# A change to a kernel

A Trainium2 kernel in raw Bass. Each change is traced through the code before it is run; then its result is given, and at the end why.

## The kernel

This version passes the check below. Parts that the changes do not touch are left out, as marked.

~~~python
from contextlib import ExitStack
import concourse.bass as bass
from concourse import mybir
ALU = mybir.AluOpType
ACT = mybir.ActivationFunctionType
F32 = mybir.dt.float32
F16 = mybir.dt.float16
BF16 = mybir.dt.bfloat16
I32 = mybir.dt.int32
AX = mybir.AxisListType
RMAX = bass.bass_isa.ReduceOp.max
P = 128
def divisor(n):
    return max(d for d in range(1, P + 1) if n % d == 0)
def reached(t, least):
    return not isinstance(t, int) or t >= least
def within(t, end):
    return not isinstance(t, int) or t < end
# ... lines 19 to 21 left out
def gps_layer(nc, x, src, dst, W1, b1, W2, b2, W_qkv, b_qkv, W_mo, b_mo,
              W_fx, b_fx, W_x, b_x, W_sl, b_sl, W_q, W_k, W_v, W_fo, b_fo, temp, out):
    N, C = x.shape
    E = src.shape[0]
    NT = P
    T = -(-N // NT)
    LAST = N - (T - 1) * NT
    NODES = T * NT
    WIN = 2
    CAP = P
    SUPER = 8
    WPS = SUPER // WIN
    SCAP = 384
    GW = 112
    G = NODES // SUPER // GW
    WPT = NT // WIN
    NW = T * WPT
# ... lines 39 to 41 left out
    UW = 4
# ... lines 43 to 51 left out
    SH = 2048.0
# ... lines 53 to 62 left out
    src_dram = nc.dram_tensor("src_scratch", (E + CAP,), I32, kind="Internal").ap()
    with ExitStack() as life:
        def sb(name, shape, dt=F32):
            return life.enter_context(nc.sbuf_tensor(name, shape, dt))
        def sem(name):
            return life.enter_context(nc.semaphore(name))
        def carve(region):
# ... lines 70 to 90 left out
        key_lo = sb("key_lo", [P, NW], F16)
        key_hi = sb("key_hi", [P, NW], F16)
        at = sb("at", [P, 2, T * P], F16)
        ident = sb("ident", [P, P])
# ... lines 95 to 99 left out
        dinv = sb("dinv", [P, T])
        dsc = sb("dsc", [P, T])
        dun = sb("dun", [P, T])
# ... lines 103 to 108 left out
        ps = life.enter_context(nc.psum_tensor("ps", [P, 8, 512], F32))
        at_f32 = at[:, :, :].rearrange("p a b -> p (a b)").bitcast(F32)
        big_f = big[:, :, :].rearrange("p a b -> p (a b)")
        hs_f32 = hs[:, :, :].rearrange("p a b -> p (a b)").bitcast(F32)
        hs2 = big_f[:, 0:T * C].bitcast(F16).rearrange("p (t c) -> p t c", c=2 * C)
# ... lines 114 to 117 left out
        take = carve(at_f32)
        wqk = take([P, CB, 2 * C])
        bqk = take([P, 2 * C])
        bvw = take([P, C])
# ... lines 122 to 134 stand in the diff
            rbase = take([GW, G])
            ridx_f = take([GW, G])
            ridx = take([GW, G], I32)
            cnt = take([GW, G])
            lo_f = take([GW, G])
            lo = take([GW, G], I32)
            cut = take([GW, G, SUPER + 1])
            sums = take([GW, G, SUPER + 1])
# ... lines 143 to 152 stand in the diff
            dl = take([GW, G, SCAP])
# ... lines 154 to 166 stand in the diff
            junk_a = take([GW, 2, SCAP])
            take = carve(hs_f32)
# ... lines 169 to 183 left out
            bpart = take([1, 3, 2 * C], BF16)
# ... lines 185 to 197 stand in the diff
            NWL = 15
# ... lines 199 to 201 left out
            def _(sp):
                with nc.allow_non_contiguous_dma(reason="every 125th edge, columns of small biases"):
                    sp.dma_start(heads.rearrange("p (c o) -> p c o", o=1),
                                 dst.rearrange("(p c l) -> p c l", c=HC, l=ROWL)[:, :, 0:1]).then_inc(head_loaded, 16)
                    sp.dma_start(src_dram[0:E].rearrange("(a n) -> a n", n=E // 15),
                                 src.rearrange("(a n) -> a n", n=E // 15)).then_inc(src_padded, 16)
                    sp.wait_ge(zeros_ready, 2)
                    sp.dma_start(src_dram[E:E + CAP].rearrange("(a n) -> a n", a=1), pad).then_inc(src_padded, 16)
# ... lines 210 to 222 left out
                    for to, of in loads:
                        sp.dma_start(to, of).then_inc(weights_loaded, 16)
# ... lines 225 to 234 left out
            def _(pool):
                nc.gpsimd.memset(ident[:, :], 0.0).then_inc(ident_sem, 1)
# ... lines 237 to 247 left out
                nc.gpsimd.affine_select(out=ident[:, :], in_=ident[:, :], compare_op=ALU.not_equal, fill=1.0,
                                        base=0, pattern=[[-1, P]], channel_multiplier=1).then_inc(ident_sem, 1)
                pool.wait_ge(ridx_ready, 1)
                for g in range(G):
                    pool.indirect_dma_start(
                        out=rowd[:, g, :], out_offset=None, in_=dst.rearrange("(r l) -> r l", l=ROWL),
                        in_offset=bass.IndirectOffsetOnAxis(ap=ridx[:, g:g + 1], axis=0)).then_inc(row_gathered, 16)
                pool.wait_ge(row_gathered, 16 * G)
                pool.wait_ge(lo_ready, 1)
                for g in range(G):
                    pool.indirect_dma_start(
# ... lines 259 to 272 stand in the diff
            def _(dve):
                steps = [0]
                def step(ins):
                    steps[0] += 1
                    ins.then_inc(dve_step, 1)
                    dve.wait_ge(dve_step, steps[0])
                v = nc.vector
                v.memset(ones[:, :], 1.0)
                v.memset(ones16, 1.0)
                v.memset(ones3, 1.0)
                v.memset(degT[:, :], 0.0)
# ... lines 284 to 293 left out
                v.tensor_copy(ident16[:, :], ident[:, :]).then_inc(ident_sem, 1)
                dve.wait_ge(rows_counted, 1)
                step(v.tensor_scalar(ridx_f, ps[0:GW, 0, 0:G], -1.0, 0.0, ALU.add, ALU.max))
                v.tensor_copy(ridx, ridx_f).then_inc(ridx_ready, 1)
# ... lines 298 to 303 left out
                v.tensor_copy(bvb, bv2.rearrange("p (b o) -> p b o", o=1).to_broadcast([P, CB, P])).then_inc(spread_ready, 1)
# ... lines 305 to 319 left out
                dve.wait_ge(row_gathered, 16 * G)
# ... lines 321 to 326 left out
                v.tensor_copy(lo, lo_f).then_inc(lo_ready, 1)
# ... lines 328 to 339 left out
                dve.wait_ge(dst_gathered, 16 * G)
                for g in range(G):
                    v.tensor_scalar(dl[:, g, :], dstg[:, g, :], wfirst[:, g:g + 1], None, ALU.subtract).then_inc(dl_ready, 1)
                    dve.wait_ge(dl_ready, g + 1)
                    for j in range(CUTS_V):
# ... lines 345 to 347 left out
                        v.tensor_scalar(junk[:, n % 2, :], dl[:, g, :], float(j), 0.0, ALU.is_lt, ALU.add,
# ... lines 349 to 351 left out
                step(v.tensor_scalar(cut[:, :, CUTS_V:], sums[:, :, CUTS_V:], -0.5, 0.5 * SCAP, ALU.mult, ALU.add))
                v.tensor_tensor(deg, cut[:, :, 1:], cut[:, :, 0:SUPER], ALU.subtract).then_inc(deg_made, 1)
# ... lines 354 to 379 stand in the diff
                v.tensor_scalar(flag[0:1, :], ps[0:1, 0, 0:1], float(E), None, ALU.not_equal)
            @block.tensor
            def _(pe):
# ... lines 383 to 391 left out
                mm.then_inc(rows_counted, 1)
# ... lines 393 to 415 left out
                for c in range(HB):
                    for i in range(CB):
                        t.matmul(ps[:, 6 + i, c * P:(c + 1) * P], lhsT=wxT[:, c, i, :], rhs=bdsl, start=True, stop=True)
# ... lines 419 to 433 stand in the diff
                t.matmul(ps[0:1, 0, 0:1], lhsT=small[0:GW, 0:1], rhs=ones[0:GW, 0:1], start=True, stop=True).then_inc(deg_turned, 1)
            @block.scalar
            def _(act):
                a = nc.scalar
                act.wait_ge(wt_turned, 1)
                a.copy(wvT.rearrange("p a b c -> p (a b c)"), ps[:, 1, :]).then_inc(wt_stored, 1)
                act.wait_ge(wt_turned, 2)
                a.copy(wxT.rearrange("p a b c -> p (a b c)"), ps[:, 2:4, :].rearrange("p a b -> p (a b)")).then_inc(wt_stored, 1)
                act.wait_ge(wprod, 1)
                a.copy(wvo.rearrange("p a b -> p (a b)"), ps[:, 4, :]).then_inc(wprod_used, 1)
                for g in range(G):
                    act.wait_ge(dl_ready, g + 1)
                    for j in range(CUTS_V, SUPER + 1):
                        n = g * (SUPER + 1 - CUTS_V) + j - CUTS_V
                        if n >= 2:
# ... lines 449 to 459 stand in the diff
            with ExitStack() as stage:
                take = carve(big_f)
                ids = take([ROWL, 1], I32)
# ... lines 463 to 473 left out
                def _(sp):
                    def load(r):
                        if reached(r, 1):
                            sp.wait_ge(g_copied, r)
                        sp.dma_start(ids, dst.rearrange("(r l o) -> r l o", l=ROWL, o=1)[bass.ds(r, 1)]
                                     .rearrange("r l o -> (r l) o")).then_inc(g_loaded, 16)
                    load(0)
                    with sp.Fori(1, ROWS) as r:
                        load(r)
                @block.gpsimd
                def _(pool):
                    nc.gpsimd.iota(iota_t, [[1, T]], base=0, channel_multiplier=0, allow_small_or_imprecise_dtypes=True)
                    nc.gpsimd.iota(iota_p, [[1, NT]], base=0, channel_multiplier=0,
                                   allow_small_or_imprecise_dtypes=True).then_inc(g_iotas, 1)
                @block.vector
                def _(dve):
                    v = nc.vector
                    dve.wait_ge(g_iotas, 1)
                    def hots(r):
# ... lines 493 to 495 left out
                        v.tensor_scalar(tile_id, ids_f, 1.0 / NT, 0.5 / NT - 0.5, ALU.mult, ALU.add).then_inc(g_step, 1)
# ... lines 497 to 510 left out
                def _(act):
                    act.wait_ge(g_counted, ROWS)
                    nc.scalar.copy(degT[0:NT, :], ps[0:NT, 1, 0:T])
                @block.tensor
                def _(pe):
                    def count(r):
                        pe.wait_ge(g_hot, r + 1)
                        nc.tensor.matmul(ps[0:NT, 1, 0:T], lhsT=hot_place, rhs=hot_tile, start=False, stop=False,
                                         skip_group_check=True).then_inc(g_counted, 1)
                    pe.wait_ge(g_hot, 1)
                    nc.tensor.matmul(ps[0:NT, 1, 0:T], lhsT=zeros[0:ROWL, 0:NT], rhs=hot_tile, start=True, stop=False,
                                     skip_group_check=True)
                    count(0)
                    with pe.Fori(1, ROWS) as r:
                        count(r)
        general = nc.values_load(flag[0:1, 0:1], min_val=0, max_val=1)
# ... lines 527 to 547 stand in the diff
            q2t_now = take([P, RING, CB, NT])
            qk2 = take([P, RING, 2 * C])
# ... lines 550 to 555 left out
            rstd = take([P, RING])
            sums = take([P, RING, 2])
# ... lines 558 to 563 stand in the diff
            qk_ready, sq_ready, recip_ready = sem("qk_ready"), sem("sq_ready"), sem("recip_ready")
            k4_ready, k2n_ready, kx_done = sem("k4_ready"), sem("k2n_ready"), sem("kx_done")
# ... lines 566 to 569 left out
            block = stage.enter_context(nc.Block())
            @block.sync
            def _(sp):
                def tile(t, b, u):
                    if within(t, T):
                        if reached(t, RING):
                            sp.wait_ge(xn_ready, t - RING + 1)
                        sp.dma_start(x_in[0:rows(t), b, :], x[bass.ds(t * NT, rows(t)), :]).then_inc(x_loaded[b], 16)
# ... lines 578 to 582 left out
                    if reached(t, 6):
                        sp.wait_ge(q2T_stored, t - 5)
                        sp.dma_start(xT_dram[bass.ds(t - 6, 1), :, CB * NT:2 * CB * NT].rearrange("t p n -> (t p) n"),
# ... lines 586 to 591 left out
            @block.vector
            def _(dve):
# ... lines 594 to 599 stand in the diff
                    dve.wait_ge(ln_step, 2 * t + 1)
                    v.memset(rstd[0:rows(t), b:b + 1], 0.0)
                    v.bn_aggr(mv[0:rows(t), b, :], st[0:rows(t), b, :]).then_inc(ln_step, 1)
                def norm(t, b):
                    dve.wait_ge(std_ready, t + 1)
                    v.reciprocal(rstd[0:rows(t), b:b + 1], rstd[0:rows(t), b:b + 1]).then_inc(rstd_ready, 1)
# ... lines 606 to 608 left out
                    v.tensor_scalar(xn[0:rows(t), b, 0:C], x_in[0:rows(t), b, :], mv[0:rows(t), b, 0:1], rstd[0:rows(t), b:b + 1],
                                    ALU.subtract, ALU.mult).then_inc(xn_ready, 1)
                    dve.wait_ge(xn_ready, t + 1)
                    v.tensor_scalar(hs[0:rows(t), bass.ds(t, 1), 0:C].rearrange("p o c -> p (o c)"), xn[0:rows(t), b, 0:C],
                                    dsc[0:rows(t), bass.ds(t, 1)], None, ALU.mult).then_inc(hi_ready, 1)
# ... lines 614 to 619 left out
                def over_sums(t, b):
# ... lines 621 to 625 left out
                    v.reciprocal(rqk[0:rows(t), b, :], rqk[0:rows(t), b, :]).then_inc(recip_ready, 1)
                    dve.wait_ge(recip_ready, 2 * t + 2)
                    v.tensor_scalar(k2n[0:rows(t), b, :], qk2[0:rows(t), b, C:2 * C], rqk[0:rows(t), b, 1:2], None,
                                    ALU.mult).then_inc(k2n_ready, 1)
                def over_norm(t, b):
# ... lines 631 to 633 left out
                    v.reciprocal(fq[0:rows(t), b:b + 1], fq[0:rows(t), b:b + 1]).then_inc(fq_step, 1)
                    dve.wait_ge(fq_step, 3 * t + 2)
                    v.tensor_tensor(fq[0:rows(t), b:b + 1], fq[0:rows(t), b:b + 1], rqk[0:rows(t), b, 0:1], ALU.mult).then_inc(fq_step, 1)
                    dve.wait_ge(fq_step, 3 * t + 3)
                    v.tensor_scalar(qk2[0:rows(t), b, 0:C], qk2[0:rows(t), b, 0:C], fq[0:rows(t), b:b + 1], None,
                                    ALU.mult).then_inc(q2f_ready, 1)
                def tile(t, b, u):
                    if reached(t, -1) and within(t, T - 1):
                        norm(t + 1, (b + 1) % RING)
                    if within(t, T - 2):
                        stats(t + 2, *shifted_slot(b, u, 2, RING))
                    if reached(t, 2):
                        over_norm(t - 2, (b - 2) % RING)
                    if reached(t, 1) and within(t, T + 1):
# ... lines 648 to 661 stand in the diff
                    mm.then_inc(xn_turned, 1)
                def project(t, b):
# ... lines 664 to 666 left out
                    te.matmul(ps[0:rows(t), 1 + b % 2, :], lhsT=ones3[:, 0:rows(t)], rhs=brow, start=True, stop=False)
                    for c in range(CB):
                        mm = te.matmul(ps[0:rows(t), 1 + b % 2, :], lhsT=xt_now[:, b, c, 0:rows(t)], rhs=wqk[:, c, :],
                                       start=False, stop=(c == CB - 1))
                    mm.then_inc(qk_ready, 1)
                def gather(t, b):
                    pe.wait_ge(k2n_ready, t + 1)
                    for c in range(CB):
                        mm = te.matmul(ps[:, 4 + c, 0:C + 2], lhsT=k2n[0:rows(t), b, c * P:(c + 1) * P],
# ... lines 676 to 679 left out
                        pe.wait_ge(q2T_stored, t - 1)
                    for c in range(CB):
                        mm = te.transpose(ps[:, 6 + b % 2, c * NT:c * NT + rows(t)],
                                          qk2[0:rows(t), b, c * P:(c + 1) * P], ident[0:rows(t), 0:rows(t)])
                    mm.then_inc(q2_turned, 1)
                def tile(t, b, u):
                    if reached(t, 0) and within(t, T):
                        project(t, b)
                    if within(t, T - 1):
                        turn(t + 1, (b + 1) % RING)
                    if reached(t, 2):
                        gather(t - 2, (b - 2) % RING)
                for c in range(CB):
                    te.matmul(ps[:, 4 + c, 0:C + 3], lhsT=zeros[:, :], rhs=wqk[:, 0, 0:C + 3], start=True, stop=False,
                              skip_group_check=True)
                pipeline(tile, T, RING, lead=1, lag=2)
                pe.wait_ge(k4_added, T)
                for c in range(CB):
                    te.matmul(ps[:, 4 + c, C + 2:C + 3], lhsT=k4_sum[:, c * P:(c + 1) * P], rhs=ones[:, 0:1],
                              start=False, stop=False, skip_group_check=True)
            @block.gpsimd
            def _(pool):
# ... lines 702 to 708 stand in the diff
                    g.tensor_tensor(k4_sum[0:rows(t), :], k4_sum[0:rows(t), :], k4[0:rows(t), b, :], ALU.add).then_inc(k4_added, 1)
                pipeline(tile, T, RING)
            @block.scalar
            def _(act):
                a = nc.scalar
                def std(t, b):
                    act.wait_ge(ln_step, 2 * t + 2)
                    a.activation(rstd[0:rows(t), b:b + 1], mv[0:rows(t), b, 1:2], ACT.Sqrt, bias=eps[0:rows(t), 0:1]).then_inc(std_ready, 1)
                def keep(t, b, u):
                    act.wait_ge(xn_turned, t + 1)
# ... lines 719 to 731 left out
                def norms(t, b):
# ... lines 733 to 736 left out
                    a.activation(nq[0:rows(t), b:b + 1], nq[0:rows(t), b:b + 1], ACT.Sqrt).then_inc(nq_root, 1)
# ... lines 738 to 740 left out
                def turned(t, b, u):
                    act.wait_ge(q2_turned, t + 1)
                    if reached(t, RING):
# ... lines 744 to 750 stand in the diff
                        std(t + 2, (b + 2) % RING)
                    if reached(t, -1) and within(t, T - 1):
# ... lines 753 to 758 stand in the diff
        with ExitStack() as stage:
            take = carve(big_f)
# ... lines 761 to 772 left out
            def _(pool):
                pool.wait_ge(split_step, 2)
                nc.gpsimd.partition_all_reduce(small[:, 11:13], small[:, 9:11], P, RMAX).then_inc(split_step, 1)
            @block.scalar
            def _(act):
                nc.scalar.activation(square, w1[:, :, :].rearrange("p a b -> p (a b)"), ACT.Square,
                                     accum_out=small[:, 10:11]).then_inc(split_step, 1)
                act.wait_ge(split_step, 3)
                nc.scalar.activation(small[:, 15:16], small[:, 12:13], ACT.Sqrt, scale=float(C * P)).then_inc(split_step, 1)
                act.wait_ge(sums_kept, 1)
                nc.scalar.activation(rn, kx[:, :, C + 2], ACT.Sqrt).then_inc(rn_step, 1)
            @block.vector
            def _(dve):
# ... lines 786 to 792 left out
                v.reciprocal(rn, rn).then_inc(rn_step, 1)
                dve.wait_ge(rn_step, 3)
                v.tensor_scalar(rn, rn, float(N) ** -0.5, None, ALU.mult).then_inc(rn_step, 1)
# ... lines 796 to 803 left out
                v.tensor_scalar(small[:, 18:20].bitcast(I32), small[:, 14:16].bitcast(I32), EXPONENT, EXPONENT,
                                ALU.bitwise_and, ALU.bitwise_xor).then_inc(split_step, 1)
                dve.wait_ge(split_step, 6)
                v.tensor_scalar(small[:, 20:22], small[:, 16:18], 2.0 ** -14, None, ALU.mult)
                v.tensor_scalar(small[:, 22:24], small[:, 18:20], 2.0 ** 13, None, ALU.mult).then_inc(split_step, 1)
# ... lines 809 to 811 left out
                v.tensor_scalar(wscaled, wlog_f, small[:, 22:23], None, ALU.mult).then_inc(split_step, 1)
# ... lines 813 to 820 left out
                for c in range(CB):
                    v.scalar_tensor_tensor(out=mp[:, c, :], in0=bvw, scalar=kx[:, c, C:C + 1],
                                           in1=ps[:, 1, c * C:(c + 1) * C], op0=ALU.mult, op1=ALU.add).then_inc(m_kept, 1)
# ... lines 824 to 827 left out
            def _(pe):
                te = nc.tensor
# ... lines 830 to 844 left out
        def stream(call, region, turned_of, residual, weights, bias, to):
# ... lines 846 to 848 left out
            with ExitStack() as stage:
# ... lines 850 to 855 left out
                def _(sp):
                    def tile(t, b, u):
                        if reached(t, NB):
                            sp.wait_ge(s_ready, t - NB + 1 + past)
                        sp.dma_start(turned_in[:, b, :], turned_of(t)).then_inc(s_loaded[b], 16)
                        sp.dma_start(rows_in[0:rows(t), b, :], residual[bass.ds(t * NT, rows(t)), :]).then_inc(s_loaded[b], 16)
                    pipeline(tile, T, NB)
                @block.gpsimd
                def _(pool):
                    def tile(t, b, u):
                        pool.wait_ge(s_loaded[b], 32 * u + 32 + 32 * past_in(b))
                        nc.gpsimd.tensor_tensor(rows_in[0:rows(t), b, :], rows_in[0:rows(t), b, :], bias[0:rows(t), :],
                                                ALU.add).then_inc(s_biased, 1)
                    pipeline(tile, T, NB)
                @block.tensor
                def _(pe):
                    def tile(t, b, u):
                        pe.wait_ge(s_loaded[b], 32 * u + 32 + 32 * past_in(b))
                        if reached(t, NB):
                            pe.wait_ge(s_ready, t - NB + 1 + past)
                        for i, w in enumerate(weights):
                            mm = nc.tensor.matmul(ps[0:rows(t), b, 0:C], lhsT=turned_in[:, b, i * NT:i * NT + rows(t)], rhs=w,
                                                  start=(i == 0), stop=(i == len(weights) - 1))
                        mm.then_inc(s_mixed, 1)
                    pipeline(tile, T, NB)
                @block.vector
                def _(dve):
                    def tile(t, b, u):
                        dve.wait_ge(s_mixed, t + 1 + past)
                        dve.wait_ge(s_biased, t + 1 + past)
                        if reached(t, NB):
                            dve.wait_ge(s_out[b], 16 * (u + past_in(b)))
                        nc.vector.tensor_tensor(res[0:rows(t), b, :], ps[0:rows(t), b, 0:C], rows_in[0:rows(t), b, :],
                                                ALU.add).then_inc(s_ready, 1)
                    pipeline(tile, T, NB)
                @block.scalar
                def _(act):
                    def tile(t, b, u):
                        act.wait_ge(s_ready, t + 1 + past)
                        act.dma_start(to[bass.ds(t * NT, rows(t)), :], res[0:rows(t), b, :]).then_inc(s_out[b], 16)
                    pipeline(tile, T, NB)
                    for b in range(NB):
                        act.wait_ge(s_out[b], 16 * (len(range(b, T, NB)) + past_in(b)))
# ... lines 899 to 905 left out
        def sum_edges(layer, halves, scratch, un):
# ... lines 907 to 910 left out
                def _(dve):
                    nc.vector.tensor_tensor(acc[0:NT], halves[0:NT, :, 0:C], halves[0:NT, :, C:2 * C], ALU.add)
                    nc.vector.memset(key_lo[:, :], 0.0).then_inc(e_wide, 1)
                @block.scalar
                def _(act):
                    act.wait_ge(e_wide, layer + 1)
                @block.gpsimd
                def _(pool):
                    pool.wait_ge(e_wide, layer + 1)
                @block.tensor
                def _(pe):
                    pe.wait_ge(e_wide, layer + 1)
                @block.sync
                def _(sp):
                    sp.wait_ge(e_wide, layer + 1)
            with ExitStack() as stage:
# ... lines 927 to 937 left out
                def _(sp):
                    sp.dma_start(h_dram.rearrange("(t p) c -> p t c", p=NT), acc[0:NT]).then_inc(e_stored, 16)
                    def load(r):
                        if reached(r, 1):
                            sp.wait_ge(e_multiplied, r * BATCHES + steps_before)
                        for to, of, s in ((src_ids, src, e_src), (dst_ids, dst, e_dst_ids)):
                            sp.dma_start(to, of.rearrange("(r l o) -> r l o", l=ROWL, o=1)[bass.ds(r, 1)]
                                         .rearrange("r l o -> (r l) o")).then_inc(s, 16)
                    load(0)
                    with sp.Fori(1, ROWS) as r:
                        load(r)
                @block.scalar
                def _(act):
                    with act.Fori(0, ROWS) as r:
                        act.wait_ge(e_dst_ids, 16 * r + 16 + 16 * rows_before)
                        nc.scalar.copy(dst_f, dst_ids).then_inc(e_dst, 1)
                @block.gpsimd
                def _(pool):
                    nc.gpsimd.iota(nodes, [[1, NODES]], base=0, channel_multiplier=0,
                                   allow_small_or_imprecise_dtypes=True).then_inc(e_nodes, 1)
                    pool.wait_ge(e_stored, 16 * layer + 16)
                    nc.gpsimd.memset(turn, 0.0).then_inc(e_turn, 1)
                    with pool.Fori(0, ROWS) as r:
                        pool.wait_ge(e_turn, r + 1 + rows_before + layer)
                        pool.wait_ge(e_src, 16 * r + 16 + 16 * rows_before)
                        nc.gpsimd.tensor_tensor(turn, turn, turn, ALU.add).then_inc(e_turn, 1)
                        pool.indirect_dma_start(
                            out=msg, out_offset=None, in_=h_dram,
                            in_offset=bass.IndirectOffsetOnAxis(ap=src_ids[:, 0:1], axis=0)).then_inc(e_gathered, 16)
# ... lines 967 to 984 left out
                def _(pe):
                    with pe.Fori(0, ROWS) as r:
                        with pe.Fori(0, BATCHES) as m:
                            pe.wait_ge(e_gathered, 16 * r + 16 + 16 * rows_before)
                            pe.wait_ge(e_hot, r * BATCHES + m + 1 + steps_before)
                            for h in range(BATCH):
                                mm = nc.tensor.matmul(ps[0:NT, h // 2, (h % 2) * C:(h % 2 + 1) * C],
                                                      lhsT=hot[:, h * NT:(h + 1) * NT], rhs=msg, start=True, stop=True)
                            mm.then_inc(e_multiplied, 1)
            with ExitStack() as stage:
# ... lines 995 to 997 left out
                def _(pool):
                    pool.wait_ge(e_scale, s0 + 1)
                    nc.gpsimd.partition_all_reduce(small[:, 3:4], small[:, 2:3], P, RMAX).then_inc(e_scale, 1)
                @block.scalar
                def _(act):
                    act.wait_ge(e_scale, s0 + 5)
                    nc.scalar.activation(halves[0:NT, :, 0:C], acc[0:NT], ACT.Identity,
                                         scale=small[0:NT, 7:8]).then_inc(e_scale, 1)
                @block.vector
                def _(dve):
# ... lines 1008 to 1014 left out
                    v.tensor_scalar(small[:, 6:7].bitcast(I32), small[:, 4:5].bitcast(I32), EXPONENT, EXPONENT,
                                    ALU.bitwise_and, ALU.bitwise_xor).then_inc(e_scale, 1)
                    dve.wait_ge(e_scale, s0 + 4)
                    v.tensor_scalar(small[:, 7:8], small[:, 6:7], 2.0 ** 13, None, ALU.mult)
                    v.tensor_scalar(small[:, 8:9], small[:, 5:6], 2.0 ** -14, None, ALU.mult).then_inc(e_scale, 1)
# ... lines 1020 to 1026 left out
        RING = 4
        BANKS = (0, 1, 6, 7)
        ALONE = 8
        with ExitStack() as stage:
# ... lines 1031 to 1034 left out
            iota_lo = take([P, P, 2], F16)
# ... lines 1036 to 1047 left out
            block = stage.enter_context(nc.Block())
            @block.gpsimd
# ... lines 1050 to 1056 stand in the diff
                    for ready, cols in ((t * UNITS + UNITS - 1, slice(0, last)), (t * UNITS + UNITS, slice(last, NT))):
                        pool.wait_ge(at_stored, ready)
                        block_t = at[:, b, bass.ds(t * P + cols.start, cols.stop - cols.start)]
                        g.tensor_tensor(block_t, block_t, ident16[:, cols], ALU.add).then_inc(looped, 1)
                def lower(t, b):
                    pool.wait_ge(z_ready, t + 1)
                    g.tensor_tensor(hs2[0:NT, bass.ds(t, 1), C:2 * C].rearrange("p t c -> p (t c)"), zs[0:NT, b, :],
                                    hs2[0:NT, bass.ds(t, 1), 0:C].rearrange("p t c -> p (t c)"),
# ... lines 1065 to 1072 left out
            def _(dve):
# ... lines 1074 to 1090 left out
                def bias(t, b):
# ... lines 1092 to 1094 left out
                    v.scalar_tensor_tensor(out=zb[0:NT, b, :], in0=ps[0:NT, 5, b * C:(b + 1) * C],
                                           scalar=dun[0:NT, bass.ds(t, 1)], in1=b1b[0:NT, :],
                                           op0=ALU.mult, op1=ALU.add).then_inc(zb_ready, 1)
# ... lines 1098 to 1107 left out
            def _(pe):
                te = nc.tensor
# ... lines 1110 to 1156 left out
            def _(act):
                a = nc.scalar
                def store(t, m, b, u):
# ... lines 1160 to 1163 left out
                    to = at[:, b, :].rearrange("p (k d) -> p k d", d=P)[:, :, m * UW * WIN:(m + 1) * UW * WIN]
# ... lines 1165 to 1167 left out
                def lows(t, b):
# ... lines 1169 to 1171 left out
                    a.copy(low[0:NT, b, :], ps[0:NT, 2 + b, C:2 * C]).then_inc(low_ready, 1)
                def keep(t, b):
# ... lines 1174 to 1176 left out
                    a.copy(aggT[:, b].rearrange("p a b -> p (a b)"), ps[:, 4, b * CB * NT:(b + 1) * CB * NT]).then_inc(aggT_ready, 1)
# ... lines 1178 to 1196 left out
            def _(sp):
                def tile(t, b, u):
                    sp.wait_ge(looped, 2 * t + 2)
                    sp.dma_start(at_dram[bass.ds(t, 1)].rearrange("t p n -> (t p) n"), at[:, b, :]).then_inc(at_out[b], 16)
                pipeline(tile, T, 2)
                for b in range(2):
                    sp.wait_ge(at_out[b], 16 * len(range(b, T, 2)))
        with nc.If(general == 1):
            sum_edges(1, hs2, hs_f32, dun2)
        take = carve(key_lo[:, :].bitcast(F32))
# ... lines 1207 to 1209 left out
        take = carve(key_hi[:, :].bitcast(F32))
        w2 = take([P, CB, C])
        b2b = take([P, C])
        take = carve(hs_f32)
# ... lines 1214 to 1216 left out
        take = carve(final_rest)
# ... lines 1218 to 1239 left out
        with ExitStack() as stage:
# ... lines 1241 to 1287 left out
            def _(pe):
                te = nc.tensor
# ... lines 1290 to 1488 left out
        with ExitStack() as stage:
# ... lines 1490 to 1492 left out
            def _(pe):
                te = nc.tensor
# ... lines 1495 to 1554 left out
            def _(dve):
# ... lines 1556 to 1558 left out
                def step(ins):
                    n[0] += 1
                    ins.then_inc(own, 1)
                    dve.wait_ge(own, n[0])
# ... lines 1563 to 1619 left out
~~~

## The check

Each version is built for the chip and then run in the instruction-level simulator with its race detector on. The run must end, and the outputs must be finite and agree with the reference within bounds. A version can fail by a data race, a semaphore race, a deadlock, NaN or inf, wrong values, a read of memory that it has not written, or a refusal by the build. The simulator fills memory that was never written with NaN and refuses most reads of bytes that still belong to an earlier tile. The race detector takes semaphore waits and drains, with what follows from them, as order. Queue order serves between TensorE's matmuls and transposes, except in the row-tile case below; on another engine it does not order a compute instruction's write after an earlier compute instruction's read, whatever the distance. It also counts as data races, when nothing orders them, two engines on one PSUM bank and 32-partition quadrant, reads included; two matmuls from different row tiles of one tiling mode into one bank and quadrant; and two Pool instructions in which different Q7 cores both read or both write the same 16 partitions, the cores being counted from each operand's start partition. A wait on an engine's compute instruction covers its earlier compute instructions. Most reads of SBUF or PSUM bytes last written under another tensor's name are refused, padding included.

## Change 1, to the kernel above

~~~diff
--- before.py
+++ after.py
@@ -122,13 +122,22 @@
         brow = take([3, 2 * C], BF16)
         ones3 = take([3, P], BF16)
         AT_USED = 2 * CB * C + 2 * C + C + C + P // 2
+        KEYS_AT = 12800
+        src_padded = sem("src_padded")
+        gathered = [sem(f"gathered{r}") for r in range(3)]
         ones = sb("ones", [P, 2])
         zeros = sb("zeros", [P, P])
         degT = sb("degT", [P, T])
         flag = sb("flag", [P, 1], I32)
         ident_sem = sem("ident_sem")
         with ExitStack() as stage:
-            take = carve(big_f)
+            take = carve(big_f[:, KEYS_AT:])
+            slot = take([GW, CAP])
+            wlo = take([GW, G, WPS], I32)
+            many = take([GW, G, WPS])
+            first = take([GW, G, WPS])
+            second = take([GW, G, WPS, CAP])
+            take = carve(big_f[:, 0:KEYS_AT])
             heads = take([HP, HC], I32)
             heads_f = take([HP, HC])
             wfirst = take([GW, G])
@@ -143,10 +152,7 @@
             below = take([GW, SUPER + 1])
             deg = take([GW, G, SUPER])
             wlo_f = take([GW, G, WPS])
-            wlo = take([GW, G, WPS], I32)
-            many = take([GW, G, WPS])
             some = take([GW, G, WPS])
-            slot = take([GW, CAP])
             degr = take([T, NT])
             ones16 = take([P, 2], F16)
             pad = take([1, CAP], I32)
@@ -154,13 +160,6 @@
             dstg = take([GW, G, SCAP], I32)
             w_lo = take([HP, G * GW])
             past = take([HP, HC, G * GW], F16)
-            take = carve(big_f[:, 2 * T * C - 6 * G * WPS * CAP:])
-            srcg = take([GW, G * WPS, CAP], I32)
-            tile_of = take([GW, G * WPS, CAP], I32)
-            src_lo = take([GW, G * WPS, CAP], I32)
-            held = take([GW, G * WPS, CAP])
-            keyl = take([GW, G * WPS, CAP])
-            keyh = take([GW, G * WPS, CAP])
             take = carve(at_f32[:, AT_USED:])
             rowd = take([GW, G, ROWL], I32)
             junk = take([GW, 2, SCAP])
@@ -185,13 +184,12 @@
             brest = take([1, 2, 2 * C])
             head_loaded, weights_loaded = sem("head_loaded"), sem("weights_loaded")
             iotas_ready, zeros_ready, past_ready = sem("iotas_ready"), sem("zeros_ready"), sem("past_ready")
-            rows_counted, ridx_ready, row_gathered = sem("rows_counted"), sem("ridx_ready"), sem("row_gathered")
-            lo_ready, src_gathered, dst_gathered = sem("lo_ready"), sem("src_gathered"), sem("dst_gathered")
-            keys_made, keys_turned, keys_stored = sem("keys_made"), sem("keys_turned"), sem("keys_stored")
+            rows_counted, ridx_ready = sem("rows_counted"), sem("ridx_ready")
+            lo_ready = sem("lo_ready")
+            row_gathered, dst_gathered = gathered[0], gathered[1]
             deg_ready, deg_stored, deg_loaded = sem("deg_ready"), sem("deg_stored"), sem("deg_loaded")
             deg_turned, wt_turned, wt_stored = sem("deg_turned"), sem("wt_turned"), sem("wt_stored")
             wprod, wprod_used, dve_step = sem("wprod"), sem("wprod_used"), sem("dve_step")
-            src_padded, cut_ready = sem("src_padded"), sem("cut_ready")
             deg_counted, act_counted, bias_split, bias_moved = sem("deg_counted"), sem("act_counted"), sem("bias_split"), sem("bias_moved")
             spread_ready = sem("spread_ready")
             block = stage.enter_context(nc.Block())
@@ -259,14 +257,6 @@
                         out=dstg[:, g, :], out_offset=None, in_=dst.rearrange("(e a) -> e a", a=1),
                         in_offset=bass.IndirectOffsetOnAxis(ap=lo[:, g:g + 1], axis=0)).then_inc(dst_gathered, 16)
                 pool.wait_ge(dst_gathered, 16 * G)
-                pool.wait_ge(cut_ready, 1)
-                pool.wait_ge(src_padded, 32)
-                for n in range(G * WPS):
-                    pool.indirect_dma_start(
-                        out=srcg[:, n, :], out_offset=None, in_=src_dram.rearrange("(e a) -> e a", a=1),
-                        in_offset=bass.IndirectOffsetOnAxis(ap=wlo[:, n // WPS, n % WPS:n % WPS + 1], axis=0)
-                    ).then_inc(src_gathered, 16)
-                pool.wait_ge(src_gathered, 16 * G * WPS)
                 pool.wait_ge(wprod_used, 2)
                 nc.gpsimd.memset(hs_f32[96:P, (T - 1) * C:T * C], 0.0)
             @block.vector
@@ -354,26 +344,16 @@
                 ends = cut[:, :, 0:SUPER].rearrange("p g (w j) -> p g w j", j=WIN)[:, :, :, 0]
                 step(v.tensor_tensor(wlo_f, ends, lo_f.rearrange("p (g o) -> p g o", o=1).to_broadcast([GW, G, WPS]),
                                      ALU.add))
-                v.tensor_copy(wlo, wlo_f).then_inc(cut_ready, 1)
+                v.tensor_copy(wlo, wlo_f)
                 dve.wait_ge(deg_made, 1)
                 pairs = deg.rearrange("p g (w j) -> p g w j", j=WIN)
                 step(v.tensor_tensor(many, pairs[:, :, :, 0], pairs[:, :, :, 1], ALU.add))
                 step(v.tensor_scalar(some, many, float(CAP), None, ALU.min))
                 v.tensor_reduce(small[0:GW, 0:1], some.rearrange("p g w -> p (g w)"), AX.X, ALU.add).then_inc(deg_ready, 1)
-                def over(y):
-                    return y.rearrange("p (w o) -> p w o", o=1).to_broadcast([GW, G * WPS, CAP])
-                slots = slot.rearrange("p (o s) -> p o s", o=1).to_broadcast([GW, G * WPS, CAP])
-                step(v.tensor_tensor(held, slots, over(many.rearrange("p g w -> p (g w)")), ALU.is_lt))
-                step(v.tensor_copy(some, pairs[:, :, :, 0]))
-                dve.wait_ge(src_gathered, 16 * G * WPS)
-                step(v.tensor_scalar(src_lo, srcg, P - 1, None, ALU.bitwise_and))
-                v.scalar_tensor_tensor(out=keyl, in0=src_lo, scalar=1.0, in1=held, op0=ALU.add, op1=ALU.mult
-                                       ).then_inc(keys_made, 1)
-                step(v.tensor_scalar(tile_of, srcg, 7, None, ALU.logical_shift_right))
-                dve.wait_ge(keys_made, 1)
-                step(v.tensor_tensor(held, slots, over(some.rearrange("p g w -> p (g w)")), ALU.is_ge))
-                v.scalar_tensor_tensor(out=keyh, in0=tile_of, scalar=float(WIN), in1=held, op0=ALU.mult, op1=ALU.add
-                                       ).then_inc(keys_made, 1)
+                step(v.tensor_copy(first, pairs[:, :, :, 0]))
+                v.tensor_tensor(second.rearrange("p g w s -> p (g w) s"),
+                                slot.rearrange("p (o s) -> p o s", o=1).to_broadcast([GW, G * WPS, CAP]),
+                                first.rearrange("p g (w o) -> p (g w) o", o=1).to_broadcast([GW, G * WPS, CAP]), ALU.is_ge)
                 dve.wait_ge(deg_turned, 1)
                 v.tensor_copy(degT[0:NT, :], ps[0:NT, 5, 0:T])
                 dve.wait_ge(deg_turned, 2)
@@ -419,15 +399,6 @@
                     mm = t.matmul(ps[:, 5, c * P:(c + 1) * P], lhsT=bxb[:, c, :], rhs=bdsl, start=True, stop=True)
                 mm.then_inc(wprod, 1)
                 pe.wait_ge(wprod_used, 2)
-                for n in range(2 * G):
-                    keys = keyl if n < G else keyh
-                    pe.wait_ge(keys_made, 1 if n < G else 2)
-                    if n >= 4:
-                        pe.wait_ge(keys_stored, n - 3)
-                    for j in range(WPS):
-                        mm = t.transpose(ps[:, 1 + n % 4, j * GW:(j + 1) * GW],
-                                         keys[:, n % G * WPS + j, :], ident[0:GW, 0:GW])
-                    mm.then_inc(keys_turned, 1)
                 pe.wait_ge(deg_loaded, 16)
                 t.transpose(ps[0:NT, 5, 0:T], degr, ident[0:T, 0:T]).then_inc(deg_turned, 1)
                 pe.wait_ge(deg_ready, 1)
@@ -449,11 +420,6 @@
                             act.wait_ge(act_counted, n - 1)
                         a.activation(junk_a[:, n % 2, :], dl[:, g, :], ACT.Sign, bias=below[:, j:j + 1],
                                      accum_out=sums[:, g, j:j + 1]).then_inc(act_counted, 1)
-                for n in range(2 * G):
-                    act.wait_ge(keys_turned, n + 1)
-                    keys, g = (key_lo if n < G else key_hi), n % G
-                    a.copy(keys[:, g * GW * WPS:(g + 1) * GW * WPS].rearrange("p (w j) -> p j w", j=WPS),
-                           ps[:, 1 + n % 4, 0:WPS * GW].rearrange("p (j w) -> p j w", w=GW)).then_inc(keys_stored, 1)
         def shifted_slot(b, u, n, ring):
             return (b + n) % ring, u + (b + n) // ring
         def count_degrees():
@@ -527,21 +493,22 @@
         with nc.If(general == 1):
             count_degrees()
         with ExitStack() as stage:
+            RING = 4
             deg_root, dinv_ready = sem("deg_root"), sem("dinv_ready")
-            block = stage.enter_context(nc.Block())
-            @block.scalar
-            def _(act):
-                nc.scalar.activation(dinv[:, :], degT[:, :], ACT.Sqrt, bias=ones[:, 0:1]).then_inc(deg_root, 1)
-            @block.vector
-            def _(dve):
-                dve.wait_ge(deg_root, 1)
-                nc.vector.reciprocal(dinv[:, :], dinv[:, :]).then_inc(dinv_ready, 1)
-                dve.wait_ge(dinv_ready, 1)
-                nc.vector.tensor_scalar(dsc[:, :], dinv[:, :], SH, None, ALU.mult)
-                nc.vector.tensor_scalar(dun[:, :], dinv[:, :], 1.0 / SH, None, ALU.mult)
-        with ExitStack() as stage:
-            RING = 4
-            take = carve(big_f)
+            parts_made, keys_made = sem("parts_made"), sem("keys_made")
+            keys_stored, keyl_ready = sem("keys_stored"), sem("keyl_ready")
+            take = carve(big_f[:, KEYS_AT:])
+            slot = take([GW, CAP])
+            wlo = take([GW, G, WPS], I32)
+            many = take([GW, G, WPS])
+            first = take([GW, G, WPS])
+            second = take([GW, G, WPS, CAP])
+            srcg = take([GW, G, WPS, CAP], I32)
+            beyond = take([GW, WPS, CAP])
+            src_lo = take([GW, 2, WPS, CAP], I32)
+            keyl = take([GW, 2, WPS, CAP])
+            keyh = take([GW, 2, WPS, CAP])
+            take = carve(big_f[:, 0:KEYS_AT])
             x_in = take([P, RING, C])
             xn = take([P, RING, C + 2])
             xt_now = take([P, RING, CB, NT])
@@ -558,6 +525,10 @@
             rqk = take([P, RING, 2])
             nq = take([P, RING])
             fq = take([P, RING])
+            before_sources = (16 * G, 16 * G, 0)
+            KEYS_LAG, KEYS_TURN = 10, 13
+            KEY_PARTS = 4 * G
+            assert KEYS_TURN + KEY_PARTS < T and WPS == 4
             x_loaded = [sem(f"x_loaded{b}") for b in range(RING)]
             x_out, q_out = [sem(f"x_out{b}") for b in range(RING)], [sem(f"q_out{b}") for b in range(RING)]
             xn_ready, xn_turned, xnT_stored = sem("xn_ready"), sem("xn_turned"), sem("xnT_stored")
@@ -594,6 +565,29 @@
                 v = nc.vector
                 v.memset(xn[:, :, C:C + 2], 1.0).then_inc(zeroed, 1)
                 dve.wait_ge(zeroed, 1)
+                dve.wait_ge(deg_root, 1)
+                v.reciprocal(dinv[:, :], dinv[:, :]).then_inc(dinv_ready, 1)
+                dve.wait_ge(dinv_ready, 1)
+                v.tensor_scalar(dsc[:, :], dinv[:, :], SH, None, ALU.mult)
+                v.tensor_scalar(dun[:, :], dinv[:, :], 1.0 / SH, None, ALU.mult).then_inc(dinv_ready, 1)
+                dve.wait_ge(dinv_ready, 2)
+                def edge_keys(g):
+                    r = g % 2
+                    dve.wait_ge(gathered[g % 3], before_sources[g % 3] + 16 * WPS * (g // 3 + 1))
+                    if g >= 2:
+                        dve.wait_ge(keyl_ready, g - 1)
+                        dve.wait_ge(xn_turned, KEYS_TURN + WPS * (g - 2) + WPS)
+                    v.tensor_scalar(src_lo[:, r], srcg[:, g], P - 1, None, ALU.bitwise_and).then_inc(parts_made, 1)
+                    v.tensor_tensor(beyond, slot.rearrange("p (o s) -> p o s", o=1).to_broadcast([GW, WPS, CAP]),
+                                    many[:, g].rearrange("p (w o) -> p w o", o=1).to_broadcast([GW, WPS, CAP]), ALU.is_ge
+                                    ).then_inc(parts_made, 1)
+                    dve.wait_ge(parts_made, 4 * g + 2)
+                    v.tensor_scalar(srcg[:, g], srcg[:, g], 7, None, ALU.logical_shift_right).then_inc(parts_made, 1)
+                    v.scalar_tensor_tensor(out=second[:, g], in0=beyond, scalar=1024.0, in1=second[:, g],
+                                           op0=ALU.mult, op1=ALU.add).then_inc(parts_made, 1)
+                    dve.wait_ge(parts_made, 4 * g + 4)
+                    v.scalar_tensor_tensor(out=keyh[:, r], in0=srcg[:, g], scalar=float(WIN), in1=second[:, g],
+                                           op0=ALU.mult, op1=ALU.add).then_inc(keys_made, 1)
                 def stats(t, b, u):
                     dve.wait_ge(x_loaded[b], 16 * u + 16)
                     v.bn_stats(st[0:rows(t), b, :], x_in[0:rows(t), b, :]).then_inc(ln_step, 1)
@@ -648,14 +642,29 @@
                         over_sums(t - 1, (b - 1) % RING)
                     if reached(t, -1) and within(t, T - 1):
                         halves(t + 1, (b + 1) % RING)
+                    if reached(t, KEYS_LAG) and (t - KEYS_LAG) % WPS == 0 and (t - KEYS_LAG) // WPS < G:
+                        edge_keys((t - KEYS_LAG) // WPS)
                 pipeline(tile, T, RING, lead=2, lag=2)
             @block.tensor
             def _(pe):
                 te = nc.tensor
+                def turn_keys(n, bank):
+                    g, high, pair = n // WPS, n % WPS // 2, n % 2
+                    if high:
+                        pe.wait_ge(keys_made, g + 1)
+                    else:
+                        pe.wait_ge(keyl_ready, g + 1)
+                    for j in range(2):
+                        te.transpose(ps[:, bank, C + j * GW:C + (j + 1) * GW],
+                                     (keyh if high else keyl)[:, g % 2, 2 * pair + j, :], ident[0:GW, 0:GW])
                 def turn(t, b):
                     pe.wait_ge(xn_ready, t + 1)
                     if reached(t, 2):
                         pe.wait_ge(xnT_stored, t - 1)
+                    if reached(t, KEYS_TURN + 2):
+                        pe.wait_ge(keys_stored, min(t - KEYS_TURN - 1, KEY_PARTS))
+                    if reached(t, KEYS_TURN) and within(t, KEYS_TURN + KEY_PARTS):
+                        turn_keys(t - KEYS_TURN, 3 * (b % 2))
                     for c in range(CB):
                         mm = te.transpose(ps[:, 3 * (b % 2), c * NT:c * NT + rows(t)],
                                           xn[0:rows(t), b, c * P:(c + 1) * P], ident[0:rows(t), 0:rows(t)])
@@ -702,7 +711,16 @@
                 g = nc.gpsimd
                 g.memset(k4_sum, 0.0).then_inc(k4_zeroed, 1)
                 pool.wait_ge(k4_zeroed, 1)
+                def gather_sources(g, j):
+                    pool.indirect_dma_start(
+                        out=srcg[:, g, j, :], out_offset=None, in_=src_dram.rearrange("(e a) -> e a", a=1),
+                        in_offset=bass.IndirectOffsetOnAxis(ap=wlo[:, g, j:j + 1], axis=0)).then_inc(gathered[g % 3], 16)
+                pool.wait_ge(src_padded, 32)
                 def tile(t, b, u):
+                    if t < WPS * G:
+                        if t % WPS == 0 and t // WPS >= 3:
+                            pool.wait_ge(parts_made, 4 * (t // WPS - 3) + 1)
+                        gather_sources(t // WPS, t % WPS)
                     pool.wait_ge(k4_ready, 2 * t + 2)
                     if reached(t, 1):
                         pool.wait_ge(k4_added, t)
@@ -744,7 +762,21 @@
                         act.wait_ge(q_out[b], 16 * u)
                     a.copy(q2t_now[:, b].rearrange("p a b -> p (a b)"),
                            ps[:, 6 + b % 2, 0:CB * NT]).then_inc(q2T_stored, 1)
+                a.activation(dinv[:, :], degT[:, :], ACT.Sqrt, bias=ones[:, 0:1]).then_inc(deg_root, 1)
+                def low_keys(g):
+                    act.wait_ge(parts_made, 4 * g + 1)
+                    if g >= 2:
+                        act.wait_ge(xn_turned, KEYS_TURN + WPS * (g - 2) + 2)
+                    a.copy(keyl[:, g % 2], src_lo[:, g % 2]).then_inc(keyl_ready, 1)
+                def store_keys(t, b):
+                    n = t - KEYS_TURN
+                    g, high, pair = n // WPS, n % WPS // 2, n % 2
+                    a.copy((key_hi if high else key_lo)[:, g * GW * WPS:(g + 1) * GW * WPS]
+                           .rearrange("p (w j) -> p j w", j=WPS)[:, 2 * pair:2 * pair + 2],
+                           ps[:, 3 * (b % 2), C:C + 2 * GW].rearrange("p (j w) -> p j w", w=GW)).then_inc(keys_stored, 1)
                 def tile(t, b, u):
+                    if reached(t, KEYS_LAG + 1) and (t - KEYS_LAG - 1) % WPS == 0 and (t - KEYS_LAG - 1) // WPS < G:
+                        low_keys((t - KEYS_LAG - 1) // WPS)
                     if reached(t, 2) and within(t, T + 2):
                         norms(t - 2, (b - 2) % RING)
                     if within(t, T - 2):
@@ -753,6 +785,8 @@
                         keep(t + 1, *shifted_slot(b, u, 1, RING))
                     if reached(t, 0) and within(t, T):
                         squares(t, b)
+                    if reached(t, KEYS_TURN - 1) and within(t, KEYS_TURN - 1 + KEY_PARTS):
+                        store_keys(t + 1, (b + 1) % RING)
                     if reached(t, 3):
                         turned(t - 3, *shifted_slot(b, u, -3, RING))
                 pipeline(tile, T, RING, lead=2, lag=3)
@@ -1050,7 +1084,7 @@
             def _(pool):
                 g = nc.gpsimd
                 g.iota(iota_hi, [[1, KC], [0, 2]], base=0, channel_multiplier=0, allow_small_or_imprecise_dtypes=True)
-                g.iota(iota_lo, [[1, P], [0, 2]], base=1, channel_multiplier=0,
+                g.iota(iota_lo, [[1, P], [0, 2]], base=0, channel_multiplier=0,
                        allow_small_or_imprecise_dtypes=True).then_inc(iotas_ready, 1)
                 def self_loops(t, b):
                     last = (UNITS - 1) * UW * WIN
~~~

### Trace

1. Hunks in diff order.
- Hunk 1: `KEYS_AT = 12800`; `src_padded` and `gathered[0..2]` declared earlier; `slot, wlo, many, first, second` carved from `big_f[:, KEYS_AT:]`, the other stage-one buffers that lie in `big_f` from `big_f[:, 0:KEYS_AT]`.
- Hunks 2 and 3: the old places of `wlo, many, slot` and the six large key buffers go.
- Hunk 4: `row_gathered, dst_gathered = gathered[0], gathered[1]`; old key semaphores go.
- Hunk 5: Pool's stage-one source gathers go, with waits on `cut_ready`, `src_padded` 32 and `src_gathered`.
- Hunk 6: DVE key arithmetic goes; `first` and `second` are made.
- Hunks 7 and 8: PE key transposes and ACT stores (banks 1 to 4) go.
- Hunk 9: the `dinv` block merges into the LN stage; key buffers are carved again at `KEYS_AT`, LN buffers from word 0.
- Hunks 10 and 11: constants, `edge_keys`, and the `dinv` work on DVE.
- Hunk 12: `turn_keys` into columns C onward of banks 0 and 3.
- Hunk 13: Pool gathers in the LN stage, after `pool.wait_ge(src_padded, 32)`.
- Hunks 14 and 15: ACT `deg_root`, `low_keys`, `store_keys`.
- Hunk 16: `iota_lo` base 1 becomes 0.

2. Carried buffers. Stage one takes `slot, wlo, many, first, second` at `KEYS_AT`; the LN stage takes the same five with the same shapes and order, so the offsets agree. `count_degrees` carves from word 0 with small visible buffers. `second` is written by `v.tensor_tensor(second..., ALU.is_ge)` after `step(v.tensor_copy(first, ...))`. All are views of `big`, so the tensor name stays the same. This closes.

3. Space after `KEYS_AT`. The removed line `big_f[:, 2 * T * C - 6 * G * WPS * CAP:]` gives a length of 2TC words. N is not printed; C is 256 by the 512-column copies. Trying T = 49, G = 7: 25088 - 12800 = 12288 words. Use: 128 + 3*28 + 2*3584 + 512 + 3*1024 = 10964. It fits at that size. The assert is 13 + 28 = 41 < 49.

4. Key values. Formerly keyl = (src_lo + 1)*held against an iota of base 1, so an excess slot gave 0. Now keyl = src_lo against base 0, and keyh = 2*tile + second + 1024*beyond. A high key near 1024 + 2T is below 2048, exact in fp16, and meets no small `iota_hi` value. Valid slots keep 2*tile + second. This closes.

5. Gather semaphores. Group 0 uses `gathered[0]`, already at 16G: DVE waits 16G + 64. Group 3 returns to it, wait 16G + 128, and is issued after `parts_made` >= 1. That increment follows DVE's wait for group 0, so no later increment can meet the first wait. Group 2 starts from 0, wait 64. The last group, 6, has wait 16G + 192, issued after `parts_made` >= 13. This closes.

6. Rings. `edge_keys(2)` at tile 18 writes `src_lo[:, 0]` after `keyl_ready` >= 1, which ends ACT's read for g = 0, and after `xn_turned` >= 17, that is `turn(16)`, which holds the last transpose of group 0 (n = 3). `low_keys(2)` waits `xn_turned` >= 15, covering `turn(14)` and low part n = 1. `turn(16)` runs in PE tile 15 and needs `norm(16)` from DVE tile 15, earlier than tile 18. No cycle is seen; the last group, g = 6, runs at tile 34 on the same pattern.

7. PSUM. `turn(13)` writes key columns 256 to 479 of bank 0 or 3, within 512. `store_keys` for that turn comes after `keep`, which waits `xn_turned` for it. The bank is next used by `turn(15)`, which waits `xnT_stored` 14 and `keys_stored` >= 1. The last trip is n = 27 at t = 40, and `turn(42)` waits `min(28, 28)` = 28. ACT and PE do not meet in a bank here.

8. `dinv`. ACT writes it and increments `deg_root`; DVE waits 1, takes the reciprocal, waits, makes `dsc` and `dun`, and waits `dinv_ready` 2 before the pipeline. This closes.

9. New Python tests such as `if t < WPS * G` and `min(t - KEYS_TURN - 1, KEY_PARTS)` need an integer t. `pipeline` is left out, so nothing is concluded from it.

10. Waits removed with the gathers. `src_gathered` and `cut_ready` belonged to removed work. `src_padded` did not: SP still executes in stage one `sp.dma_start(src_dram[E:E + CAP]..., pad).then_inc(src_padded, 16)`. That DMA reads SBUF buffer `pad`. Formerly `pool.wait_ge(src_padded, 32)` inside the stage-one block ensured that the read had ended before the block closed. Which printed wait does so now?

11. The only printed one is Pool's, inside the LN block. It orders Pool and what follows Pool, including the source gathers, but neither SP nor DVE at the start of that block. Where does `pad` lie? Allocations before it, in words: heads HC, heads_f HC, wfirst G, six of G, cut 9G, sums 9G, below 9, deg 8G, wlo_f 4G, some 4G, degr 128, ones16 1. The sum is 2*HC + 41G + 138. With G = 7 this is 425 + 2*HC; for a small HC, such as 8, `pad` is words 441 to 568 of partition 0.

12. The LN stage takes `x_in` first, words 0 to 1023 of `big_f[:, 0:KEYS_AT]`. Slot 1 is words 256 to 511 and slot 2 is 512 to 767. SP's `tile` loads t = 1 and t = 2 with `sp.dma_start(x_in[0:rows(t), b, :], ...)`; `if reached(t, RING)` is false for them, so no wait precedes them. They write partition 0 over the bytes that the pad DMA reads.

13. Does something else order the pair? Both go through SP, but the Trainium skill (DMA: Bandwidth & Descriptors) says that DMAs spread over independent engines, that nothing orders DMAs across those engines, and that only the full completion semaphore is an order. The check adds that on an engine other than TensorE queue order does not place a compute instruction's write after an earlier compute instruction's read. `weights_loaded` counts other DMAs. A block's end can join engines, but DMA completion is a semaphore increment; the kernel writes explicit final waits such as `sp.wait_ge(at_out[b], ...)` for that purpose. SP lines 225 to 234 are left out; no printed line there waits on `src_padded`.

14. Could Pool's later wait reach SP? The first loads that depend on progress are t >= 4, through `xn_ready` from DVE, which needs nothing from Pool by then. Loads 1 and 2 come earlier still. The pair stays unordered on every schedule, whatever its timing. The DRAM side is sound: the gathers read `src_dram` after 32.

15. Weighing. The key arithmetic, semaphore reuse, rings and PSUM sharing close. The remaining fault is the write of `x_in` slots 1 and 2 over `pad`, whose outgoing DMA is no longer awaited before the stage ends. The forecast is a data race in SBUF, met at the start of the LN stage; the residual doubt is the left-out SP lines and the unseen end of a block.

Verdict before the run: it fails with a data race (chance of passing: 24 in 100).

### Result

The version passed the check. It also gave the right result on a Trainium2 chip.

## Why change 1 passed

A near version was refused by the build:

~~~text
AssertionError: tensor_tensor on nc.gpsimd: is_ge with in0 dt.float32, in1 dt.float32 and out dt.float32 has no Pool-engine datapath: with a floating-point out the Pool engine runs only pow, or add, subtract and mult on floating-point inputs (neuron-cc: NCC_IBIR766 "the Pool engine only supports pow/add/subtract/mult for float TensorTensor", or NCC_IXCG966 / NCC_IXCG083 when in0 is a 32- or 64-bit integer); use nc.vector.tensor_tensor
  line 728, in _: pipeline(tile, T, RING)
  line 21, in pipeline: body(t, t % unroll, t // unroll)
  line 723, in tile: places(t // WPS)
  line 715, in places: g_.tensor_tensor(to[:, g % 2], slots, count[:, g].rearrange("p (w o) -> p w o", o=1)
~~~

From that version to this one (the hunks that bear on the fault; 9 others are left out):

~~~diff
--- before.py
+++ after.py
@@ -136,4 +137,5 @@
             many = take([GW, G, WPS])
             first = take([GW, G, WPS])
+            second = take([GW, G, WPS, CAP])
             take = carve(big_f[:, 0:KEYS_AT])
             heads = take([HP, HC], I32)
@@ -348,5 +351,8 @@
                 step(v.tensor_scalar(some, many, float(CAP), None, ALU.min))
                 v.tensor_reduce(small[0:GW, 0:1], some.rearrange("p g w -> p (g w)"), AX.X, ALU.add).then_inc(deg_ready, 1)
-                v.tensor_copy(first, pairs[:, :, :, 0])
+                step(v.tensor_copy(first, pairs[:, :, :, 0]))
+                v.tensor_tensor(second.rearrange("p g w s -> p (g w) s"),
+                                slot.rearrange("p (o s) -> p o s", o=1).to_broadcast([GW, G * WPS, CAP]),
+                                first.rearrange("p g (w o) -> p (g w) o", o=1).to_broadcast([GW, G * WPS, CAP]), ALU.is_ge)
                 dve.wait_ge(deg_turned, 1)
                 v.tensor_copy(degT[0:NT, :], ps[0:NT, 5, 0:T])
@@ -498,9 +503,8 @@
             many = take([GW, G, WPS])
             first = take([GW, G, WPS])
+            second = take([GW, G, WPS, CAP])
             srcg = take([GW, G, WPS, CAP], I32)
-            second = take([GW, 2, WPS, CAP])
-            beyond = take([GW, 2, WPS, CAP])
+            beyond = take([GW, WPS, CAP])
             src_lo = take([GW, 2, WPS, CAP], I32)
-            tile_of = take([GW, 2, WPS, CAP], I32)
             keyl = take([GW, 2, WPS, CAP])
             keyh = take([GW, 2, WPS, CAP])
@@ -568,15 +574,18 @@
                 def edge_keys(g):
                     r = g % 2
-                    dve.wait_ge(src_gathered[g], 16 * WPS)
+                    dve.wait_ge(gathered[g % 3], before_sources[g % 3] + 16 * WPS * (g // 3 + 1))
                     if g >= 2:
                         dve.wait_ge(keyl_ready, g - 1)
-                        dve.wait_ge(keys_turned, 2 * g - 2)
+                        dve.wait_ge(xn_turned, KEYS_TURN + WPS * (g - 2) + WPS)
                     v.tensor_scalar(src_lo[:, r], srcg[:, g], P - 1, None, ALU.bitwise_and).then_inc(parts_made, 1)
-                    v.tensor_scalar(tile_of[:, r], srcg[:, g], 7, None, ALU.logical_shift_right).then_inc(parts_made, 1)
-                    dve.wait_ge(places_ready, 2 * g + 2)
-                    v.scalar_tensor_tensor(out=second[:, r], in0=beyond[:, r], scalar=1024.0, in1=second[:, r],
+                    v.tensor_tensor(beyond, slot.rearrange("p (o s) -> p o s", o=1).to_broadcast([GW, WPS, CAP]),
+                                    many[:, g].rearrange("p (w o) -> p w o", o=1).to_broadcast([GW, WPS, CAP]), ALU.is_ge
+                                    ).then_inc(parts_made, 1)
+                    dve.wait_ge(parts_made, 4 * g + 2)
+                    v.tensor_scalar(srcg[:, g], srcg[:, g], 7, None, ALU.logical_shift_right).then_inc(parts_made, 1)
+                    v.scalar_tensor_tensor(out=second[:, g], in0=beyond, scalar=1024.0, in1=second[:, g],
                                            op0=ALU.mult, op1=ALU.add).then_inc(parts_made, 1)
-                    dve.wait_ge(parts_made, 3 * g + 3)
-                    v.scalar_tensor_tensor(out=keyh[:, r], in0=tile_of[:, r], scalar=float(WIN), in1=second[:, r],
+                    dve.wait_ge(parts_made, 4 * g + 4)
+                    v.scalar_tensor_tensor(out=keyh[:, r], in0=srcg[:, g], scalar=float(WIN), in1=second[:, g],
                                            op0=ALU.mult, op1=ALU.add).then_inc(keys_made, 1)
                 def stats(t, b, u):
@@ -707,19 +715,11 @@
                     pool.indirect_dma_start(
                         out=srcg[:, g, j, :], out_offset=None, in_=src_dram.rearrange("(e a) -> e a", a=1),
-                        in_offset=bass.IndirectOffsetOnAxis(ap=wlo[:, g, j:j + 1], axis=0)).then_inc(src_gathered[g], 16)
-                def places(g):
-                    if g >= 2:
-                        pool.wait_ge(keys_made, g - 1)
-                    slots = slot.rearrange("p (o s) -> p o s", o=1).to_broadcast([GW, WPS, CAP])
-                    for to, count in ((second, first), (beyond, many)):
-                        g_.tensor_tensor(to[:, g % 2], slots, count[:, g].rearrange("p (w o) -> p w o", o=1)
-                                         .to_broadcast([GW, WPS, CAP]), ALU.is_ge).then_inc(places_ready, 1)
-                g_ = g
+                        in_offset=bass.IndirectOffsetOnAxis(ap=wlo[:, g, j:j + 1], axis=0)).then_inc(gathered[g % 3], 16)
                 pool.wait_ge(src_padded, 32)
                 def tile(t, b, u):
                     if t < WPS * G:
+                        if t % WPS == 0 and t // WPS >= 3:
+                            pool.wait_ge(parts_made, 4 * (t // WPS - 3) + 1)
                         gather_sources(t // WPS, t % WPS)
-                        if t % WPS == WPS - 1:
-                            places(t // WPS)
                     pool.wait_ge(k4_ready, 2 * t + 2)
                     if reached(t, 1):
~~~

The rule comes from the near version's message: on Pool, `tensor_tensor` with a floating-point output runs only pow, or add, subtract and mult on floating-point inputs. The near version's `places` gave `nc.gpsimd` two `ALU.is_ge` comparisons of float32 slots and counts, and the build refused the call.

Here `places` is gone. Stage one computes `second` for all groups with `v.tensor_tensor(second.rearrange(...), ..., ALU.is_ge)`, after `step(v.tensor_copy(first, ...))`. `edge_keys` computes `beyond` with `v.tensor_tensor(beyond, ..., ALU.is_ge)`. The compute that Pool keeps in the LN stage's printed lines is the memset and the float `ALU.add` into `k4_sum`.

The move makes `beyond` a single buffer and shifts `srcg` in place. `dve.wait_ge(parts_made, 4 * g + 2)` ends the read into `src_lo` before the shift and completes `beyond`. `dve.wait_ge(parts_made, 4 * g + 4)` ends the use of `beyond` before the next group rewrites it.

The pass shows that the check found no unordered pair on `pad` either. Which line orders that transfer is not visible: the left-out SP lines or the end of the block may do it, and the real offset depends on the unprinted `HC`. That part is likely, not shown.

The trace in hindsight. The forecast was wrong. Steps 13 and 14 turned "no printed line there waits on `src_padded`" into "unordered on every schedule", although SP lines were left out and the effect of a block's end was unknown. Step 11 also assumed `HC` as 8 to put `pad` at words 441 to 568, so the overlap with `x_in` slots 1 and 2 was never established, though steps 12 and 15 state it as fact. The printed code supported an open question only.

No step tested whether each comparison sits on an engine that supports it. The lines `v.tensor_tensor(second..., ALU.is_ge)`, `v.tensor_tensor(beyond, ..., ALU.is_ge)` and `g.tensor_tensor(k4_sum..., ALU.add)` would have answered that. Step 6 followed `src_lo` and the turns but skipped the in-place write of `srcg[:, g]` and the reuse of `beyond`, which the two `parts_made` waits protect.

Step 9 left integer t open; the near run's `body(t, t % unroll, t // unroll)` reached `places(t // WPS)` past the test `t < WPS * G`. Recounting the waits in steps 5 to 7 and the 10964 words in step 3 finds them right for G = 7.

To carry over. When work moves between Pool and the Vector engine, check each operation with its dtypes against what that engine runs, then the waits that protect any buffer made single or rewritten in place. A removed DMA wait proves a data race in memory only if the overlap and the absence of any other order are both established.
